# A change to a kernel

A Trainium2 kernel in raw Bass. Each change is traced through the code before it is run; then its result is given, and at the end why.

## The inputs

From the reference program:

~~~python
kernel_name = 'mk_rec_standalone_d1_rec_r8_ea7a4e'
_drawn_inputs = setup_inputs
def setup_inputs(seed: int=0):
    np.random.seed(seed)
    _w = jnp.asarray
    def _rec_inputs():
        import jax
        import jax.numpy as jnp
        _rk = jax.random.key(seed)
        r_input = -0.000520686 + 1.00062 * jax.random.normal(jax.random.fold_in(_rk, 1), (512, 64, 16), jnp.float32)
        return r_input
    r_input = _rec_inputs()
    def _L0_rec_setup():
        import jax, jax.numpy as jnp
        import numpy as np
        BATCH, FIELDS, EMBED = (256, 64, 16)
        LAYERS = [128, 128, 128]
        key = jax.random.key(seed)
        ks = jax.random.split(key, 7)
        inp = {'input': jax.random.normal(ks[0], (BATCH, FIELDS, EMBED), dtype=jnp.float32)}
        in_ch = [FIELDS * FIELDS, FIELDS * LAYERS[0], FIELDS * LAYERS[1]]
        for i, (cin, cout) in enumerate(zip(in_ch, LAYERS)):
            scale = 1.0 / np.sqrt(cin)
            inp[f'W{i}'] = jax.random.uniform(ks[1 + 2 * i], (cout, cin), jnp.float32, -scale, scale)
            inp[f'b{i}'] = jax.random.uniform(ks[2 + 2 * i], (cout,), jnp.float32, -scale, scale)
        return inp
    _L0_rec_all = _L0_rec_setup()
    _L0_rec_in = {k: v for k, v in _L0_rec_all.items() if k in ('W0', 'b0', 'W1', 'b1', 'W2', 'b2')}
    del _L0_rec_all
    return {'r_input': r_input, 'L0_rec_W0': _L0_rec_in['W0'], 'L0_rec_b0': _L0_rec_in['b0'], 'L0_rec_W1': _L0_rec_in['W1'], 'L0_rec_b1': _L0_rec_in['b1'], 'L0_rec_W2': _L0_rec_in['W2'], 'L0_rec_b2': _L0_rec_in['b2']}
def setup_inputs(seed=0):
    import zlib
    import numpy as np
    out = dict(_drawn_inputs(seed))
    spreads = {}
    factors = {}
    for name, (base, spread) in spreads.items():
        noise = np.random.default_rng([zlib.crc32(name.encode()), seed]).standard_normal(out[name].shape)
        drawn = base * np.exp(spread * noise) if base else spread * noise
        out[name] = jnp.asarray(drawn.astype(out[name].dtype))
    for name, factor in factors.items():
        out[name] = (out[name] * factor).astype(out[name].dtype)
    return out
~~~

## The kernel

This version passes the check below.

~~~python
from contextlib import ExitStack
import concourse.bass as bass
from concourse import mybir
F32 = mybir.dt.float32
F32R = mybir.dt.float32r
ALU = mybir.AluOpType
ACT = mybir.ActivationFunctionType
AX = mybir.AxisListType
B, F, D = 512, 64, 16
O = 128
P = 128
L = 3
TILE_B = P // D
TILES = 4
GROUP = TILES * P
GROUP_B = TILES * TILE_B
GROUPS = B // GROUP_B
QUARTERS = 4
QG = GROUPS // QUARTERS
QB = B // QUARTERS
ZT = F // 4 + 1
ZLAST = F // 2
ZSLOTS = 11
CF = 4
CHUNK = CF * O
CHUNKS = F // CF
YB = 4
HELPED = (1, 4, 6, 9, 12, 14)
HN = len(HELPED)
SUMMED = tuple(c for c in range(CHUNKS) if c not in HELPED)
SN = CF * len(SUMMED)
POOL_STEPS = HN + 1
HSLOTS = 3
LAYER2_AT = 11
def zslot(t):
    return t % ZSLOTS
def zuses(slot):
    return len(range(slot, ZT, ZSLOTS))
def cin_kernel(nc, x, w0, b0, w1, b1, w2, b2, out):
    with ExitStack() as ctx:
        def sb(name, shape, dt=F32):
            return ctx.enter_context(nc.sbuf_tensor(name, shape, dt))
        def ps(name, shape):
            return ctx.enter_context(nc.psum_tensor(name, shape, F32))
        def sem(name):
            return ctx.enter_context(nc.semaphore(name))
        w1h = sb("w1h", [P, CHUNKS, CHUNK], F32R)
        w1l = sb("w1l", [P, CHUNKS, CHUNK], F32R)
        w2t = sb("w2t", [P, F, O])
        gram = sb("gram", [P, F, QB])
        w0s = sb("w0s", [P, ZT, O])
        z = sb("z", [P, ZSLOTS, GROUP])
        xg = sb("xg", [P, GROUP])
        x1h = sb("x1h", [P, GROUP], F32R)
        x1l = sb("x1l", [P, GROUP], F32R)
        x0t = sb("x0t", [P, TILES, F])
        bd = sb("bd", [P, TILES, F, TILE_B])
        acc = sb("acc", [P, 2, CF, O])
        prod = sb("prod", [P, HSLOTS, CF, O])
        pacc = sb("pacc", [P, CF, O])
        fold = sb("fold", [P, 2, O])
        x2 = sb("x2", [P, 2, O])
        ident = sb("ident", [P, P])
        own = sb("own", [P, TILE_B])
        b0c = sb("b0c", [P, 1])
        b2c = sb("b2c", [P, 1])
        b0d = sb("b0d", [P, 1])
        b2d = sb("b2d", [P, 1])
        b1r = sb("b1r", [P, O])
        sums0 = sb("sums0", [P, (GROUPS + 1) * GROUP_B])
        sums1 = sb("sums1", [P, B])
        sums2 = sb("sums2", [P, B])
        w1raw = w2t[:].rearrange("p f o -> p (f o)")
        w2raw = gram[:].rearrange("p f b -> p (f b)")
        w0raw = w2raw[:, 0:F * F]
        w0pair = w2raw[:, F * F:F * F + ZT * P]
        outs = bd[:].rearrange("p t f b -> p (t f b)")[:, 0:(B // P) * L * O].rearrange(
            "p (r n) -> p r n", r=B // P)
        y = [ps(f"y{i}", [P, CHUNK]) for i in range(YB)]
        l0 = ps("l0", [P, GROUP])
        gp = ps("gp", [P, F, TILE_B])
        xt = ps("xt", [P, TILES, F])
        s1 = ps("s1", [P, TILE_B])
        l2 = xt[:].rearrange("p t f -> p (t f)")[:, 0:QB]
        w0_loaded = sem("w0_loaded")
        w1_loaded = sem("w1_loaded")
        w2_loaded = sem("w2_loaded")
        bias_loaded = sem("bias_loaded")
        ones_set = sem("ones_set")
        consts_made = sem("consts_made")
        pair_made = sem("pair_made")
        bias_made = sem("bias_made")
        prep_made = sem("prep_made")
        w1h_made = sem("w1h_made")
        xg_loaded = sem("xg_loaded")
        b_loaded = [sem(f"b_loaded{i}") for i in range(ZSLOTS)]
        z_made = sem("z_made")
        z_used = sem("z_used")
        xt_made = sem("xt_made")
        x0t_made = sem("x0t_made")
        bd_made = sem("bd_made")
        x1h_made = sem("x1h_made")
        x1l_made = sem("x1l_made")
        l0_used = sem("l0_used")
        y_made = sem("y_made")
        y_used = [sem(f"y_used{i}") for i in range(YB)]
        acc_step = sem("acc_step")
        prod_made = sem("prod_made")
        pool_step = sem("pool_step")
        x2_made = sem("x2_made")
        gp_made = sem("gp_made")
        gp_used = sem("gp_used")
        l2_made = sem("l2_made")
        l2_used = sem("l2_used")
        sums_made = sem("sums_made")
        turned = sem("turned")
        outs_made = [sem("outs_made0"), sem("outs_made1")]
        stored = sem("stored")
        W0_STEPS = -(-ZT // 4)
        PREP = [("w0", r, r % YB) for r in range(W0_STEPS)]
        PREP += [("w1", c, c % YB) for c in range(CHUNKS)]
        PREP += [("w2", c, c % YB) for c in range(CHUNKS)]
        def uses(steps, bank):
            return sum(b == bank for _, _, b in steps)
        def z_rows(t):
            return P if t < ZT - 1 else ZLAST
        def tile_added(tile):
            return SN * tile + 2 * SN
        def x2_ready(tile):
            return tile + 3
        def layer2_ready(tile):
            return tile + 3
        def pool_at(tile, step):
            return POOL_STEPS * tile + (POOL_STEPS + 1 + step)
        block = ctx.enter_context(nc.Block())
        @block.sync
        def _(sp):
            def front(n, first):
                if first:
                    rows = x[0:GROUP_B]
                else:
                    rows = x[bass.ds((n % GROUPS) * GROUP_B, GROUP_B), :, :]
                    sp.wait_ge(z_made, ZT * n)
                    sp.wait_ge(xt_made, n)
                for half in range(2):
                    sp.dma_start(xg[half * F:(half + 1) * F, :].rearrange("f (b d) -> f b d", d=D),
                                 rows.rearrange("b f d -> f b d")).then_inc(xg_loaded, 16)
                sp.wait_ge(xg_loaded, 32 * n + 32)
                for t in range(ZT):
                    if t >= ZSLOTS:
                        sp.wait_ge(z_used, ZT * n + (t - ZSLOTS + 1))
                    elif t == 0 and not first:
                        sp.wait_ge(z_used, ZT * n)
                    shift, slot = 2 * t, zslot(t)
                    if t < ZT - 1:
                        for half in range(2):
                            sp.dma_start(z[half * F:(half + 1) * F, slot, :],
                                         xg[shift + half:shift + half + F, :]).then_inc(b_loaded[slot], 16)
                    else:
                        sp.dma_start(z[0:ZLAST, slot, :], xg[shift:shift + ZLAST, :]).then_inc(b_loaded[slot], 32)
            front(0, True)
            with sp.Fori(0, QUARTERS) as q:
                with sp.Fori(0, QG) as i:
                    front(q * QG + i + 1, False)
            for r in range(B // P):
                sp.wait_ge(outs_made[r % 2], r // 2 + 1)
                sp.dma_start(out[r * P:(r + 1) * P, :], outs[:, r, :]).then_inc(stored, 16)
            sp.wait_ge(stored, 16 * (B // P))
        @block.gpsimd
        def _(pool):
            pool.sem_inc(pool_step, POOL_STEPS + 1)
            pool.sem_inc(x2_made, 2)
            nc.gpsimd.memset(ident[:], 0.0)
            nc.gpsimd.memset(own[:], 1.0).then_inc(ones_set, 1)
            pool.wait_ge(ones_set, 1)
            nc.gpsimd.affine_select(out=ident[:], in_=ident[:], compare_op=ALU.not_equal, fill=1.0, base=0,
                                    pattern=[[-1, P]], channel_multiplier=1).then_inc(ones_set, 1)
            nc.gpsimd.affine_select(out=own[:], in_=own[:], compare_op=ALU.is_ge, fill=0.0, base=0,
                                    pattern=[[-D, TILE_B]], channel_multiplier=1).then_inc(ones_set, 1)
            pool.wait_ge(ones_set, 3)
            nc.gpsimd.affine_select(out=own[:], in_=own[:], compare_op=ALU.is_ge, fill=0.0, base=D - 1,
                                    pattern=[[D, TILE_B]], channel_multiplier=-1).then_inc(consts_made, 1)
            def product(n, t):
                slot, rows = zslot(t), z_rows(t)
                of_group = len(range(slot, ZT, ZSLOTS))
                pool.wait_ge(b_loaded[slot], 32 * (of_group * n + t // ZSLOTS + 1))
                nc.gpsimd.tensor_tensor(z[0:rows, slot, :], z[0:rows, slot, :], xg[0:rows, :],
                                        ALU.mult).then_inc(z_made, 1)
            def add_products(tile, h):
                pool.wait_ge(prod_made, HN * tile + (HN + h + 1))
                pool.wait_ge(pool_step, pool_at(tile, h - 1))
                if h == 1:
                    nc.gpsimd.tensor_tensor(pacc[:], prod[:, 0], prod[:, 1], ALU.add).then_inc(pool_step, 1)
                else:
                    nc.gpsimd.tensor_tensor(pacc[:], pacc[:], prod[:, h % HSLOTS], ALU.add).then_inc(pool_step, 1)
            def combine(tile, j):
                pool.wait_ge(acc_step, tile_added(tile))
                pool.wait_ge(pool_step, pool_at(tile, HN - 1))
                nc.gpsimd.tensor_tensor(pacc[:], pacc[:], acc[:, j % 2], ALU.add).then_inc(pool_step, 1)
                pool.wait_ge(pool_step, pool_at(tile, HN))
                nc.gpsimd.tensor_tensor(fold[:], pacc[:, 0:2], pacc[:, 2:4], ALU.add).then_inc(pool_step, 1)
                pool.wait_ge(pool_step, pool_at(tile, HN + 1))
                pool.wait_ge(gp_made, layer2_ready(tile - 2))
                nc.gpsimd.tensor_tensor(x2[:, j % 2], fold[:, 0], fold[:, 1], ALU.add).then_inc(x2_made, 1)
            for t in range(ZT):
                product(0, t)
            with pool.Fori(0, QUARTERS) as q:
                with pool.Fori(0, QG) as i:
                    n = q * QG + i
                    ahead = list(range(ZT))
                    for j in range(TILES):
                        tile = n * TILES + j
                        for h in range(1, HN):
                            add_products(tile, h)
                            if h in (2, 3, 4) and len(ahead) > ZT - ZSLOTS:
                                product(n + 1, ahead.pop(0))
                        combine(tile, j)
                    for t in ahead:
                        product(n + 1, t)
        @block.scalar
        def _(act):
            act.sem_inc(gp_used, 1)
            act.sem_inc(prod_made, HN)
            act.dma_start(w0raw, w0).then_inc(w0_loaded, 16)
            act.dma_start(b0c[:], b0.rearrange("(p a) -> p a", a=1)).then_inc(bias_loaded, 16)
            act.dma_start(b2c[:], b2.rearrange("(p a) -> p a", a=1)).then_inc(bias_loaded, 16)
            act.dma_start(b1r[:], b1.rearrange("(a o) -> a o", a=1).to_broadcast((P, O))).then_inc(bias_loaded, 16)
            act.dma_start(w1raw, w1).then_inc(w1_loaded, 16)
            def front(n):
                act.wait_ge(xt_made, n + 1)
                act.wait_ge(acc_step, tile_added(n * TILES - 1))
                act.wait_ge(prod_made, HN * TILES * n + HN)
                nc.scalar.copy(x0t[:], xt[:]).then_inc(x0t_made, 1)
                act.wait_ge(z_used, ZT * n + ZT)
                nc.scalar.activation(x1h[:], l0[:], ACT.Identity, bias=b0c[:, 0:1]).then_inc(x1h_made, 1)
            def layer2_out(tile, i, j):
                act.wait_ge(gp_made, layer2_ready(tile))
                nc.scalar.copy(gram[:, :, bass.ds(i * GROUP_B + j * TILE_B, TILE_B)], gp[:])
                nc.scalar.copy(sums1[:, bass.ds(tile * TILE_B, TILE_B)], s1[:]).then_inc(gp_used, 1)
            def multiply(tile, j, c):
                h = HELPED.index(c)
                act.wait_ge(y_made, CHUNKS * tile + c + 1)
                before = (h - HSLOTS) % HN
                act.wait_ge(pool_step, pool_at(tile, max(before, 1) - (POOL_STEPS if h < HSLOTS else 0)))
                for k in range(CF):
                    f = CF * c + k
                    last = nc.scalar.activation(prod[:, h % HSLOTS, k, :], y[c % YB][:, k * O:(k + 1) * O],
                                                ACT.Copy, scale=x0t[:, j, f:f + 1])
                last.then_inc(prod_made, 1)
            act.wait_ge(bias_loaded, 48)
            for k, (what, r, bank) in enumerate(PREP):
                if what == "w1" and r == 0:
                    act.dma_start(w2raw, w2).then_inc(w2_loaded, 16)
                    front(0)
                act.wait_ge(prep_made, k + 1)
                if what == "w0" and r < W0_STEPS - 1:
                    nc.scalar.copy(w0s[:, 4 * r:4 * r + 4, :], y[bank][:].rearrange("p (t o) -> p t o", o=O)) \
                        .then_inc(y_used[bank], 1)
                elif what == "w0":
                    nc.scalar.copy(w0s[0:ZLAST, ZT - 1, :], y[bank][0:ZLAST, 0:O]).then_inc(y_used[bank], 1)
                elif what == "w1":
                    nc.scalar.copy(w1h[:, r, :], y[bank][:]).then_inc(w1h_made, 1)
                else:
                    nc.scalar.copy(w2t[:, CF * r:CF * r + CF, :], y[bank][:].rearrange("p (f o) -> p f o", o=O)) \
                        .then_inc(y_used[bank], 1)
            act.wait_ge(bias_made, 1)
            with act.Fori(0, QUARTERS) as q:
                with act.Fori(0, QG) as i:
                    n = q * QG + i
                    act.wait_ge(x0t_made, n + 1)
                    for j in range(TILES):
                        tile = n * TILES + j
                        for c in range(CHUNKS):
                            if c in HELPED:
                                multiply(tile, j, c)
                            if c == LAYER2_AT and j > 0:
                                layer2_out(tile - 1, i, j - 1)
                    front(n + 1)
                    layer2_out(n * TILES + TILES - 1, i, TILES - 1)
                act.wait_ge(l2_made, q + 1)
                nc.scalar.activation(sums2[:, bass.ds(q * QB, QB)], l2, ACT.Identity,
                                     bias=b2d[:, 0:1]).then_inc(l2_used, 1)
            for r in range(0, B // P, 2):
                act.wait_ge(turned, r + 1)
                nc.scalar.copy(outs[:, r, :], y[r][:, 0:L * O]).then_inc(outs_made[0], 1)
        @block.vector
        def _(dve):
            dve.sem_inc(acc_step, SN)
            dve.wait_ge(w0_loaded, 16)
            for s in range(F // 2 + 1):
                to = s * F
                if s == 0:
                    nc.vector.tensor_copy(w0pair[:, 0:F], w0raw[:, 0:F * F:F + 1])
                    continue
                whole = F - s if s < F // 2 else ZLAST
                a = w0raw[:, s:s + (whole - 1) * (F + 1) + 1:F + 1]
                b = w0raw[:, s * F:s * F + (whole - 1) * (F + 1) + 1:F + 1]
                last = nc.vector.tensor_tensor(w0pair[:, to:to + whole], a, b, ALU.add)
                if s < F // 2:
                    r = F - s
                    a = w0raw[:, r * F:r * F + (s - 1) * (F + 1) + 1:F + 1]
                    b = w0raw[:, r:r + (s - 1) * (F + 1) + 1:F + 1]
                    last = nc.vector.tensor_tensor(w0pair[:, to + r:to + F], a, b, ALU.add)
            last.then_inc(pair_made, 1)
            dve.wait_ge(bias_loaded, 48)
            nc.vector.tensor_scalar(b0d[:], b0c[:], float(D), None, ALU.mult)
            nc.vector.tensor_scalar(b2d[:], b2c[:], float(D), None, ALU.mult).then_inc(bias_made, 1)
            def own_rows(n, j, first):
                if not first:
                    dve.wait_ge(gp_made, layer2_ready(n * TILES + (j - TILES)))
                shape = [P, F, TILE_B]
                nc.vector.tensor_tensor(bd[:, j], x0t[:, j, :].unsqueeze(2).to_broadcast(shape),
                                        own[:].unsqueeze(1).to_broadcast(shape), ALU.mult).then_inc(bd_made, 1)
            def front(n, first):
                dve.wait_ge(x0t_made, n + 1)
                for j in range(TILES - 1):
                    own_rows(n, j, first)
                dve.wait_ge(x1h_made, n + 1)
                nc.vector.scalar_tensor_tensor(out=x1l[:], in0=l0[:], scalar=b0c[:, 0:1], in1=x1h[:].bitcast(F32),
                                               op0=ALU.add, op1=ALU.subtract).then_inc(x1l_made, 1)
                to = sums0[:, 0:GROUP_B] if first else sums0[:, bass.ds(n * GROUP_B, GROUP_B)]
                nc.vector.tensor_reduce(to, l0[:].rearrange("p (b d) -> p b d", d=D), AX.X,
                                        ALU.add).then_inc(l0_used, 1)
                own_rows(n, TILES - 1, first)
            def add_fields(tile, j, c):
                m = SUMMED.index(c)
                if m == 0:
                    dve.wait_ge(x2_made, x2_ready(tile - 2))
                dve.wait_ge(y_made, CHUNKS * tile + c + 1)
                for k in range(CF):
                    f = CF * c + k
                    to, of = acc[:, j % 2, k, :], y[c % YB][:, k * O:(k + 1) * O]
                    if m > 0 and k % 2 == 0:
                        dve.wait_ge(acc_step, SN * tile + (SN + CF * (m - 1) + k + 2))
                    if m == 0 and k > 0:
                        ins = nc.vector.tensor_scalar(to, of, x0t[:, j, f:f + 1], None, ALU.mult)
                    else:
                        ins = nc.vector.scalar_tensor_tensor(out=to, in0=of, scalar=x0t[:, j, f:f + 1],
                                                             in1=b1r[:] if m == 0 else to,
                                                             op0=ALU.mult, op1=ALU.add)
                    ins.then_inc(acc_step, 1)
            dve.wait_ge(consts_made, 1)
            front(0, True)
            for k, (what, r, bank) in enumerate(PREP):
                if what == "w1":
                    dve.wait_ge(w1h_made, r + 1)
                    nc.vector.tensor_tensor(w1l[:, r, :], y[bank][:], w1h[:, r, :].bitcast(F32),
                                            ALU.subtract).then_inc(y_used[bank], 1)
            with dve.Fori(0, QUARTERS) as q:
                with dve.Fori(0, QG) as i:
                    n = q * QG + i
                    for j in range(TILES):
                        for c in SUMMED:
                            add_fields(n * TILES + j, j, c)
                    front(n + 1, False)
            dve.wait_ge(l0_used, GROUPS + 1)
            nc.vector.tensor_scalar(sums0[:, 0:B], sums0[:, 0:B], b0d[:, 0:1], None, ALU.add).then_inc(sums_made, 1)
            for r in range(1, B // P, 2):
                dve.wait_ge(turned, r + 1)
                nc.vector.tensor_copy(outs[:, r, :], y[r][:, 0:L * O]).then_inc(outs_made[1], 1)
        @block.tensor
        def _(pe):
            pe.sem_inc(gp_made, 2)
            def front(n, first):
                if not first:
                    pe.wait_ge(l0_used, n)
                for t in range(ZT):
                    rows = z_rows(t)
                    pe.wait_ge(z_made, ZT * n + t + 1)
                    nc.tensor.matmul(l0[:], w0s[0:rows, t, :], z[0:rows, zslot(t), :], start=(t == 0),
                                     stop=(t == ZT - 1)).then_inc(z_used, 1)
                    if t == 2:
                        for j in range(TILES):
                            last = nc.tensor.transpose(xt[:, j, :], xg[0:F, j * P:(j + 1) * P], ident[0:F, 0:F])
                        last.then_inc(xt_made, 1)
            def layer2(tile, j):
                pe.wait_ge(x2_made, x2_ready(tile))
                pe.wait_ge(bd_made, tile + 1)
                pe.wait_ge(gp_used, tile + 1)
                nc.tensor.matmul(gp[:].rearrange("p f b -> p (f b)"), x2[:, j % 2],
                                 bd[:, j].rearrange("p f b -> p (f b)"), start=True, stop=True)
                nc.tensor.matmul(s1[:], x2[:, j % 2], own[:], start=True, stop=True).then_inc(gp_made, 1)
            def chunk(tile, j, c):
                before, late = (c - YB) % CHUNKS, c < YB
                if before in HELPED:
                    value = HN * tile + (HN + HELPED.index(before) + 1) - (HN if late else 0)
                    pe.wait_ge(prod_made, value)
                else:
                    value = SN * tile + (SN + CF * SUMMED.index(before) + CF) - (SN if late else 0)
                    pe.wait_ge(acc_step, value)
                cols = slice(j * P, (j + 1) * P)
                nc.tensor.matmul(y[c % YB][:], x1h[:, cols], w1h[:, c, :], start=True, stop=False)
                nc.tensor.matmul(y[c % YB][:], x1h[:, cols], w1l[:, c, :], start=False, stop=False)
                nc.tensor.matmul(y[c % YB][:], x1l[:, cols], w1h[:, c, :], start=False, stop=True) \
                    .then_inc(y_made, 1)
            pe.wait_ge(consts_made, 1)
            for k, (what, r, bank) in enumerate(PREP):
                if (what, r) == ("w0", 0):
                    pe.wait_ge(pair_made, 1)
                if (what, r) == ("w1", 0):
                    for i in range(YB):
                        pe.wait_ge(y_used[i], uses(PREP[:k], i))
                    front(0, True)
                    pe.wait_ge(w1_loaded, 16)
                if (what, r) == ("w2", 0):
                    pe.wait_ge(w2_loaded, 16)
                if uses(PREP[:k], bank):
                    pe.wait_ge(y_used[bank], uses(PREP[:k], bank))
                if what == "w0":
                    for t in range(4 * r, min(4 * r + 4, ZT)):
                        rows = z_rows(t)
                        last = nc.tensor.transpose(y[bank][0:rows, (t % 4) * O:(t % 4 + 1) * O],
                                                   w0pair[:, t * P:t * P + rows], ident[:])
                else:
                    raw = (w1raw if what == "w1" else w2raw).rearrange("o (h f) -> o f h", f=F)
                    for k4 in range(CF):
                        last = nc.tensor.transpose(y[bank][:, k4 * O:(k4 + 1) * O], raw[:, CF * r + k4, :], ident[:])
                last.then_inc(prep_made, 1)
            for i in range(YB):
                pe.wait_ge(y_used[i], uses(PREP, i))
            with pe.Fori(0, QUARTERS) as q:
                with pe.Fori(0, QG) as i:
                    n = q * QG + i
                    pe.wait_ge(x1h_made, n + 1)
                    pe.wait_ge(x1l_made, n + 1)
                    for j in range(TILES):
                        for c in range(CHUNKS):
                            chunk(n * TILES + j, j, c)
                            if c == LAYER2_AT and j > 0:
                                layer2(n * TILES + j - 1, j - 1)
                    front(n + 1, False)
                    layer2(n * TILES + TILES - 1, TILES - 1)
                pe.wait_ge(gp_used, q * (QG * TILES) + QG * TILES + 1)
                pe.wait_ge(x0t_made, q * QG + QG + 1)
                for f in range(F):
                    last = nc.tensor.matmul(l2, w2t[:, f, :], gram[:, f, :], start=(f == 0), stop=(f == F - 1))
                last.then_inc(l2_made, 1)
            pe.wait_ge(sums_made, 1)
            pe.wait_ge(l2_used, QUARTERS)
            for r in range(B // P):
                for k, sums in enumerate((sums0, sums1, sums2)):
                    last = nc.tensor.transpose(y[r][:, k * O:(k + 1) * O], sums[:, r * P:(r + 1) * P], ident[:])
                last.then_inc(turned, 1)
_INS = ["r_input", "L0_rec_W0", "L0_rec_b0", "L0_rec_W1", "L0_rec_b1", "L0_rec_W2", "L0_rec_b2"]
_OUTS = [((B, L * O), "float32")]
def kernel(**inputs):
    import numpy as _np
    import concourse.bacc as _bacc
    from concourse import mybir as _mybir
    from concourse.bass_utils import run_bass_kernel_spmd as _run
    nc = _bacc.Bacc("TRN2", target_bir_lowering=False, num_devices=1)
    arrays, args = {}, []
    for name in _INS:
        a = _np.ascontiguousarray(inputs[name])
        arrays[f"in_{name}_dram"] = a
        args.append(nc.dram_tensor(f"in_{name}_dram", a.shape, _mybir.dt.from_np(a.dtype), kind="ExternalInput").ap())
    for i, (shape, dtype) in enumerate(_OUTS):
        dt = _mybir.dt.from_np(_np.dtype(dtype))
        args.append(nc.dram_tensor(f"out_{i}_dram", shape, dt, kind="ExternalOutput").ap())
    cin_kernel(nc, *args)
    r = _run(nc, [arrays], core_ids=[0])
    got = tuple(r.results[0][f"out_{i}_dram"] for i in range(len(_OUTS)))
    return got[0]
~~~

## The check

Each version is built for the chip and then run in the instruction-level simulator with its race detector on. The run must end, and the outputs must be finite and agree with the reference within bounds. A version can fail by a data race, a semaphore race, a deadlock, NaN or inf, wrong values, a read of memory that it has not written, or a refusal by the build. The simulator fills memory that was never written with NaN and refuses most reads of bytes that still belong to an earlier tile.

## Change 1, to the kernel above

~~~diff
--- before.py
+++ after.py
@@ -20,18 +20,24 @@
 QB = B // QUARTERS
 ZT = F // 4 + 1
 ZLAST = F // 2
-ZSLOTS = 11
+ZSLOTS = 8
 CF = 4
 CHUNK = CF * O
 CHUNKS = F // CF
 YB = 4
-HELPED = (1, 4, 6, 9, 12, 14)
+HELPED = (2, 6, 10, 14)
 HN = len(HELPED)
 SUMMED = tuple(c for c in range(CHUNKS) if c not in HELPED)
 SN = CF * len(SUMMED)
+HSLOTS = 2
 POOL_STEPS = HN + 1
-HSLOTS = 3
-LAYER2_AT = 11
+LAYER2_AT = 12
+QUARTER_AT = CHUNKS + 3
+AHEAD_AT = [10 + t * 44 // (ZT - 1) for t in range(ZT)]
+TURN_AT = 30
+SPLIT_AT = AHEAD_AT[-1] + 1
+W2_AT = 8
+PRODUCTS_IN = (5, 5, 5, 2)
 def zslot(t):
     return t % ZSLOTS
 def zuses(slot):
@@ -54,7 +60,7 @@
         x1h = sb("x1h", [P, GROUP], F32R)
         x1l = sb("x1l", [P, GROUP], F32R)
         x0t = sb("x0t", [P, TILES, F])
-        bd = sb("bd", [P, TILES, F, TILE_B])
+        bd = sb("bd", [P, 2, F, TILE_B])
         acc = sb("acc", [P, 2, CF, O])
         prod = sb("prod", [P, HSLOTS, CF, O])
         pacc = sb("pacc", [P, CF, O])
@@ -67,20 +73,20 @@
         b0d = sb("b0d", [P, 1])
         b2d = sb("b2d", [P, 1])
         b1r = sb("b1r", [P, O])
-        sums0 = sb("sums0", [P, (GROUPS + 1) * GROUP_B])
+        sums0 = sb("sums0", [P, B])
         sums1 = sb("sums1", [P, B])
-        sums2 = sb("sums2", [P, B])
+        sums2 = sb("sums2", [P, QB + B])
         w1raw = w2t[:].rearrange("p f o -> p (f o)")
         w2raw = gram[:].rearrange("p f b -> p (f b)")
         w0raw = w2raw[:, 0:F * F]
         w0pair = w2raw[:, F * F:F * F + ZT * P]
-        outs = bd[:].rearrange("p t f b -> p (t f b)")[:, 0:(B // P) * L * O].rearrange(
+        outs = z[:].rearrange("p t n -> p (t n)")[:, 0:(B // P) * L * O].rearrange(
             "p (r n) -> p r n", r=B // P)
         y = [ps(f"y{i}", [P, CHUNK]) for i in range(YB)]
         l0 = ps("l0", [P, GROUP])
-        gp = ps("gp", [P, F, TILE_B])
+        gp = ps("gp", [P, F * TILE_B])
         xt = ps("xt", [P, TILES, F])
-        s1 = ps("s1", [P, TILE_B])
+        s1 = ps("s1", [P, CHUNK])
         l2 = xt[:].rearrange("p t f -> p (t f)")[:, 0:QB]
         w0_loaded = sem("w0_loaded")
         w1_loaded = sem("w1_loaded")
@@ -92,6 +98,8 @@
         bias_made = sem("bias_made")
         prep_made = sem("prep_made")
         w1h_made = sem("w1h_made")
+        w2_turned = sem("w2_turned")
+        w2_kept = sem("w2_kept")
         xg_loaded = sem("xg_loaded")
         b_loaded = [sem(f"b_loaded{i}") for i in range(ZSLOTS)]
         z_made = sem("z_made")
@@ -119,7 +127,6 @@
         W0_STEPS = -(-ZT // 4)
         PREP = [("w0", r, r % YB) for r in range(W0_STEPS)]
         PREP += [("w1", c, c % YB) for c in range(CHUNKS)]
-        PREP += [("w2", c, c % YB) for c in range(CHUNKS)]
         def uses(steps, bank):
             return sum(b == bank for _, _, b in steps)
         def z_rows(t):
@@ -132,6 +139,14 @@
             return tile + 3
         def pool_at(tile, step):
             return POOL_STEPS * tile + (POOL_STEPS + 1 + step)
+        FIRST, LAST = slice(0, TILES - 1), slice(TILES - 1, TILES)
+        def columns(tiles):
+            return slice(tiles.start * P, tiles.stop * P)
+        def groups(engine, body):
+            body(0, "first")
+            with engine.Fori(1, GROUPS - 1) as n:
+                body(n, "inner")
+            body(GROUPS - 1, "last")
         block = ctx.enter_context(nc.Block())
         @block.sync
         def _(sp):
@@ -139,7 +154,7 @@
                 if first:
                     rows = x[0:GROUP_B]
                 else:
-                    rows = x[bass.ds((n % GROUPS) * GROUP_B, GROUP_B), :, :]
+                    rows = x[bass.ds(n * GROUP_B, GROUP_B), :, :]
                     sp.wait_ge(z_made, ZT * n)
                     sp.wait_ge(xt_made, n)
                 for half in range(2):
@@ -149,8 +164,8 @@
                 for t in range(ZT):
                     if t >= ZSLOTS:
                         sp.wait_ge(z_used, ZT * n + (t - ZSLOTS + 1))
-                    elif t == 0 and not first:
-                        sp.wait_ge(z_used, ZT * n)
+                    elif not first:
+                        sp.wait_ge(z_used, ZT * (n - 1) + (max(range(zslot(t), ZT, ZSLOTS)) + 1))
                     shift, slot = 2 * t, zslot(t)
                     if t < ZT - 1:
                         for half in range(2):
@@ -159,9 +174,8 @@
                     else:
                         sp.dma_start(z[0:ZLAST, slot, :], xg[shift:shift + ZLAST, :]).then_inc(b_loaded[slot], 32)
             front(0, True)
-            with sp.Fori(0, QUARTERS) as q:
-                with sp.Fori(0, QG) as i:
-                    front(q * QG + i + 1, False)
+            with sp.Fori(1, GROUPS) as n:
+                front(n, False)
             for r in range(B // P):
                 sp.wait_ge(outs_made[r % 2], r // 2 + 1)
                 sp.dma_start(out[r * P:(r + 1) * P, :], outs[:, r, :]).then_inc(stored, 16)
@@ -193,50 +207,94 @@
                     nc.gpsimd.tensor_tensor(pacc[:], prod[:, 0], prod[:, 1], ALU.add).then_inc(pool_step, 1)
                 else:
                     nc.gpsimd.tensor_tensor(pacc[:], pacc[:], prod[:, h % HSLOTS], ALU.add).then_inc(pool_step, 1)
-            def combine(tile, j):
+            def combine(tile, slot):
                 pool.wait_ge(acc_step, tile_added(tile))
                 pool.wait_ge(pool_step, pool_at(tile, HN - 1))
-                nc.gpsimd.tensor_tensor(pacc[:], pacc[:], acc[:, j % 2], ALU.add).then_inc(pool_step, 1)
+                nc.gpsimd.tensor_tensor(pacc[:], pacc[:], acc[:, slot], ALU.add).then_inc(pool_step, 1)
                 pool.wait_ge(pool_step, pool_at(tile, HN))
                 nc.gpsimd.tensor_tensor(fold[:], pacc[:, 0:2], pacc[:, 2:4], ALU.add).then_inc(pool_step, 1)
                 pool.wait_ge(pool_step, pool_at(tile, HN + 1))
                 pool.wait_ge(gp_made, layer2_ready(tile - 2))
-                nc.gpsimd.tensor_tensor(x2[:, j % 2], fold[:, 0], fold[:, 1], ALU.add).then_inc(x2_made, 1)
+                nc.gpsimd.tensor_tensor(x2[:, slot], fold[:, 0], fold[:, 1], ALU.add).then_inc(x2_made, 1)
+            def body(n, kind):
+                ahead = iter(range(ZT))
+                for j in range(TILES):
+                    tile = n * TILES + j
+                    mine = PRODUCTS_IN[j] if kind != "last" else 0
+                    for _ in range(min(mine, 2)):
+                        product(n + 1, next(ahead))
+                    if kind != "first" or j > 0:
+                        combine(tile - 1, (j - 1) % 2)
+                    for h in range(1, HN):
+                        if 2 + h <= mine:
+                            product(n + 1, next(ahead))
+                        add_products(tile, h)
             for t in range(ZT):
                 product(0, t)
-            with pool.Fori(0, QUARTERS) as q:
-                with pool.Fori(0, QG) as i:
-                    n = q * QG + i
-                    ahead = list(range(ZT))
-                    for j in range(TILES):
-                        tile = n * TILES + j
-                        for h in range(1, HN):
-                            add_products(tile, h)
-                            if h in (2, 3, 4) and len(ahead) > ZT - ZSLOTS:
-                                product(n + 1, ahead.pop(0))
-                        combine(tile, j)
-                    for t in ahead:
-                        product(n + 1, t)
+            groups(pool, body)
+            combine(GROUPS * TILES - 1, 1)
         @block.scalar
         def _(act):
             act.sem_inc(gp_used, 1)
             act.sem_inc(prod_made, HN)
+            def load(to, of, loaded):
+                part = F * O // 8
+                for k in range(8):
+                    act.dma_start(to[:, k * part:(k + 1) * part], of[:, k * part:(k + 1) * part]).then_inc(loaded, 16)
             act.dma_start(w0raw, w0).then_inc(w0_loaded, 16)
             act.dma_start(b0c[:], b0.rearrange("(p a) -> p a", a=1)).then_inc(bias_loaded, 16)
             act.dma_start(b2c[:], b2.rearrange("(p a) -> p a", a=1)).then_inc(bias_loaded, 16)
             act.dma_start(b1r[:], b1.rearrange("(a o) -> a o", a=1).to_broadcast((P, O))).then_inc(bias_loaded, 16)
-            act.dma_start(w1raw, w1).then_inc(w1_loaded, 16)
-            def front(n):
+            load(w1raw, w1, w1_loaded)
+            def fields(n, tiles, first):
                 act.wait_ge(xt_made, n + 1)
-                act.wait_ge(acc_step, tile_added(n * TILES - 1))
-                act.wait_ge(prod_made, HN * TILES * n + HN)
-                nc.scalar.copy(x0t[:], xt[:]).then_inc(x0t_made, 1)
-                act.wait_ge(z_used, ZT * n + ZT)
-                nc.scalar.activation(x1h[:], l0[:], ACT.Identity, bias=b0c[:, 0:1]).then_inc(x1h_made, 1)
-            def layer2_out(tile, i, j):
+                if not first:
+                    act.wait_ge(acc_step, tile_added((n - 1) * TILES + (tiles.stop - 1)))
+                    act.wait_ge(prod_made, HN * TILES * n - HN * TILES + HN * (tiles.stop + 1))
+                nc.scalar.copy(x0t[:, tiles, :], xt[:, tiles, :]).then_inc(x0t_made, 1)
+            def upper(n, tiles, first):
+                if tiles == FIRST:
+                    act.wait_ge(z_used, ZT * n + ZT)
+                elif not first:
+                    act.wait_ge(y_made, CHUNKS * TILES * n)
+                nc.scalar.activation(x1h[:, columns(tiles)], l0[:, columns(tiles)], ACT.Identity,
+                                     bias=b0c[:, 0:1]).then_inc(x1h_made, 1)
+            def layer2_out(tile, to):
                 act.wait_ge(gp_made, layer2_ready(tile))
-                nc.scalar.copy(gram[:, :, bass.ds(i * GROUP_B + j * TILE_B, TILE_B)], gp[:])
-                nc.scalar.copy(sums1[:, bass.ds(tile * TILE_B, TILE_B)], s1[:]).then_inc(gp_used, 1)
+                nc.scalar.copy(gram[:, :, bass.ds(to, TILE_B)], gp[:].rearrange("p (f b) -> p f b", f=F))
+                nc.scalar.copy(sums1[:, bass.ds(tile * TILE_B, TILE_B)], s1[:, 0:TILE_B]).then_inc(gp_used, 1)
+            def quarter_out(q):
+                act.wait_ge(l2_made, q)
+                nc.scalar.activation(sums2[:, bass.ds(q * QB, QB)], l2, ACT.Identity,
+                                     bias=b2d[:, 0:1]).then_inc(l2_used, 1)
+            def w2_out(c):
+                act.wait_ge(w2_turned, c + 1)
+                nc.scalar.copy(w2t[:, CF * c:CF * c + CF, :], (gp, s1)[c % 2][:].rearrange("p (f o) -> p f o", o=O)) \
+                    .then_inc(w2_kept, 1)
+            def body(n, kind):
+                act.wait_ge(x0t_made, 2 * n + 1)
+                for e in range(TILES * CHUNKS):
+                    j, c = divmod(e, CHUNKS)
+                    tile = n * TILES + j
+                    if e == 1 and kind != "first":
+                        upper(n, LAST, False)
+                    if e == 7 and kind != "first":
+                        fields(n, LAST, False)
+                    if e == CHUNKS * (TILES - 1):
+                        act.wait_ge(x0t_made, 2 * n + 2)
+                    if c in HELPED:
+                        multiply(tile, j, c)
+                    if kind == "first" and W2_AT <= e - 1 < W2_AT + CHUNKS:
+                        w2_out(e - 1 - W2_AT)
+                    if c == LAYER2_AT + 1 and (kind != "first" or j > 0):
+                        before = (n * TILES + (j - 1) + QG * TILES) % (QG * TILES) if kind != "first" else j - 1
+                        layer2_out(tile - 1, before * TILE_B)
+                    if e == QUARTER_AT + 1 and kind == "inner":
+                        with act.If_eq(act.to_reg(n % QG), 0):
+                            quarter_out(n // QG)
+                    if e == SPLIT_AT and kind != "last":
+                        upper(n + 1, FIRST, False)
+                        fields(n + 1, FIRST, False)
             def multiply(tile, j, c):
                 h = HELPED.index(c)
                 act.wait_ge(y_made, CHUNKS * tile + c + 1)
@@ -250,36 +308,22 @@
             act.wait_ge(bias_loaded, 48)
             for k, (what, r, bank) in enumerate(PREP):
                 if what == "w1" and r == 0:
-                    act.dma_start(w2raw, w2).then_inc(w2_loaded, 16)
-                    front(0)
+                    load(w2raw, w2, w2_loaded)
+                    for tiles in (FIRST, LAST):
+                        fields(0, tiles, True)
+                        upper(0, tiles, True)
                 act.wait_ge(prep_made, k + 1)
                 if what == "w0" and r < W0_STEPS - 1:
                     nc.scalar.copy(w0s[:, 4 * r:4 * r + 4, :], y[bank][:].rearrange("p (t o) -> p t o", o=O)) \
                         .then_inc(y_used[bank], 1)
                 elif what == "w0":
                     nc.scalar.copy(w0s[0:ZLAST, ZT - 1, :], y[bank][0:ZLAST, 0:O]).then_inc(y_used[bank], 1)
-                elif what == "w1":
+                else:
                     nc.scalar.copy(w1h[:, r, :], y[bank][:]).then_inc(w1h_made, 1)
-                else:
-                    nc.scalar.copy(w2t[:, CF * r:CF * r + CF, :], y[bank][:].rearrange("p (f o) -> p f o", o=O)) \
-                        .then_inc(y_used[bank], 1)
             act.wait_ge(bias_made, 1)
-            with act.Fori(0, QUARTERS) as q:
-                with act.Fori(0, QG) as i:
-                    n = q * QG + i
-                    act.wait_ge(x0t_made, n + 1)
-                    for j in range(TILES):
-                        tile = n * TILES + j
-                        for c in range(CHUNKS):
-                            if c in HELPED:
-                                multiply(tile, j, c)
-                            if c == LAYER2_AT and j > 0:
-                                layer2_out(tile - 1, i, j - 1)
-                    front(n + 1)
-                    layer2_out(n * TILES + TILES - 1, i, TILES - 1)
-                act.wait_ge(l2_made, q + 1)
-                nc.scalar.activation(sums2[:, bass.ds(q * QB, QB)], l2, ACT.Identity,
-                                     bias=b2d[:, 0:1]).then_inc(l2_used, 1)
+            groups(act, body)
+            layer2_out(GROUPS * TILES - 1, (QG * TILES - 1) * TILE_B)
+            quarter_out(QUARTERS)
             for r in range(0, B // P, 2):
                 act.wait_ge(turned, r + 1)
                 nc.scalar.copy(outs[:, r, :], y[r][:, 0:L * O]).then_inc(outs_made[0], 1)
@@ -305,23 +349,21 @@
             dve.wait_ge(bias_loaded, 48)
             nc.vector.tensor_scalar(b0d[:], b0c[:], float(D), None, ALU.mult)
             nc.vector.tensor_scalar(b2d[:], b2c[:], float(D), None, ALU.mult).then_inc(bias_made, 1)
-            def own_rows(n, j, first):
-                if not first:
-                    dve.wait_ge(gp_made, layer2_ready(n * TILES + (j - TILES)))
+            def own_rows(tile, j):
+                dve.wait_ge(gp_made, layer2_ready(tile - 2))
                 shape = [P, F, TILE_B]
-                nc.vector.tensor_tensor(bd[:, j], x0t[:, j, :].unsqueeze(2).to_broadcast(shape),
+                nc.vector.tensor_tensor(bd[:, j % 2], x0t[:, j, :].unsqueeze(2).to_broadcast(shape),
                                         own[:].unsqueeze(1).to_broadcast(shape), ALU.mult).then_inc(bd_made, 1)
-            def front(n, first):
-                dve.wait_ge(x0t_made, n + 1)
-                for j in range(TILES - 1):
-                    own_rows(n, j, first)
-                dve.wait_ge(x1h_made, n + 1)
-                nc.vector.scalar_tensor_tensor(out=x1l[:], in0=l0[:], scalar=b0c[:, 0:1], in1=x1h[:].bitcast(F32),
-                                               op0=ALU.add, op1=ALU.subtract).then_inc(x1l_made, 1)
-                to = sums0[:, 0:GROUP_B] if first else sums0[:, bass.ds(n * GROUP_B, GROUP_B)]
+            def lower(n, tiles):
+                dve.wait_ge(x1h_made, 2 * n + (1 if tiles == FIRST else 2))
+                cols = columns(tiles)
+                nc.vector.scalar_tensor_tensor(out=x1l[:, cols], in0=l0[:, cols], scalar=b0c[:, 0:1],
+                                               in1=x1h[:, cols].bitcast(F32), op0=ALU.add,
+                                               op1=ALU.subtract).then_inc(x1l_made, 1)
+            def sum_elements(n):
+                to = sums0[:, bass.ds(n * GROUP_B, GROUP_B)]
                 nc.vector.tensor_reduce(to, l0[:].rearrange("p (b d) -> p b d", d=D), AX.X,
                                         ALU.add).then_inc(l0_used, 1)
-                own_rows(n, TILES - 1, first)
             def add_fields(tile, j, c):
                 m = SUMMED.index(c)
                 if m == 0:
@@ -339,21 +381,32 @@
                                                              in1=b1r[:] if m == 0 else to,
                                                              op0=ALU.mult, op1=ALU.add)
                     ins.then_inc(acc_step, 1)
+            def body(n, kind):
+                dve.wait_ge(x0t_made, 2 * n + 1)
+                for e in range(TILES * CHUNKS):
+                    j, c = divmod(e, CHUNKS)
+                    if e == 2 and kind != "first":
+                        lower(n, LAST)
+                        sum_elements(n)
+                    if e == CHUNKS * (TILES - 1):
+                        dve.wait_ge(x0t_made, 2 * n + 2)
+                    if c in SUMMED:
+                        add_fields(n * TILES + j, j, c)
+                    if c == 5:
+                        own_rows(n * TILES + j, j)
+                    if e == SPLIT_AT and kind != "last":
+                        lower(n + 1, FIRST)
             dve.wait_ge(consts_made, 1)
-            front(0, True)
+            lower(0, FIRST)
+            lower(0, LAST)
+            sum_elements(0)
             for k, (what, r, bank) in enumerate(PREP):
                 if what == "w1":
                     dve.wait_ge(w1h_made, r + 1)
                     nc.vector.tensor_tensor(w1l[:, r, :], y[bank][:], w1h[:, r, :].bitcast(F32),
                                             ALU.subtract).then_inc(y_used[bank], 1)
-            with dve.Fori(0, QUARTERS) as q:
-                with dve.Fori(0, QG) as i:
-                    n = q * QG + i
-                    for j in range(TILES):
-                        for c in SUMMED:
-                            add_fields(n * TILES + j, j, c)
-                    front(n + 1, False)
-            dve.wait_ge(l0_used, GROUPS + 1)
+            groups(dve, body)
+            dve.wait_ge(l0_used, GROUPS)
             nc.vector.tensor_scalar(sums0[:, 0:B], sums0[:, 0:B], b0d[:, 0:1], None, ALU.add).then_inc(sums_made, 1)
             for r in range(1, B // P, 2):
                 dve.wait_ge(turned, r + 1)
@@ -361,25 +414,33 @@
         @block.tensor
         def _(pe):
             pe.sem_inc(gp_made, 2)
-            def front(n, first):
-                if not first:
-                    pe.wait_ge(l0_used, n)
-                for t in range(ZT):
-                    rows = z_rows(t)
-                    pe.wait_ge(z_made, ZT * n + t + 1)
-                    nc.tensor.matmul(l0[:], w0s[0:rows, t, :], z[0:rows, zslot(t), :], start=(t == 0),
-                                     stop=(t == ZT - 1)).then_inc(z_used, 1)
-                    if t == 2:
-                        for j in range(TILES):
-                            last = nc.tensor.transpose(xt[:, j, :], xg[0:F, j * P:(j + 1) * P], ident[0:F, 0:F])
-                        last.then_inc(xt_made, 1)
-            def layer2(tile, j):
+            def layer0(n, t):
+                rows = z_rows(t)
+                pe.wait_ge(z_made, ZT * n + t + 1)
+                nc.tensor.matmul(l0[:], w0s[0:rows, t, :], z[0:rows, zslot(t), :], start=(t == 0),
+                                 stop=(t == ZT - 1)).then_inc(z_used, 1)
+            def turn_fields():
+                for j in range(TILES):
+                    last = nc.tensor.transpose(xt[:, j, :], xg[0:F, j * P:(j + 1) * P], ident[0:F, 0:F])
+                last.then_inc(xt_made, 1)
+            def turn_w2(c):
+                if c >= 2:
+                    pe.wait_ge(w2_kept, c - 1)
+                for k in range(CF):
+                    last = nc.tensor.transpose((gp, s1)[c % 2][:, k * O:(k + 1) * O],
+                                               w2raw.rearrange("o (h f) -> o f h", f=F)[:, CF * c + k, :], ident[:])
+                last.then_inc(w2_turned, 1)
+            def quarter(q):
+                pe.wait_ge(gp_used, q * (QG * TILES) + 1)
+                for f in range(F):
+                    last = nc.tensor.matmul(l2, w2t[:, f, :], gram[:, f, :], start=(f == 0), stop=(f == F - 1))
+                last.then_inc(l2_made, 1)
+            def layer2(tile, slot):
                 pe.wait_ge(x2_made, x2_ready(tile))
                 pe.wait_ge(bd_made, tile + 1)
                 pe.wait_ge(gp_used, tile + 1)
-                nc.tensor.matmul(gp[:].rearrange("p f b -> p (f b)"), x2[:, j % 2],
-                                 bd[:, j].rearrange("p f b -> p (f b)"), start=True, stop=True)
-                nc.tensor.matmul(s1[:], x2[:, j % 2], own[:], start=True, stop=True).then_inc(gp_made, 1)
+                nc.tensor.matmul(gp[:], x2[:, slot], bd[:, slot].rearrange("p f b -> p (f b)"), start=True, stop=True)
+                nc.tensor.matmul(s1[:, 0:TILE_B], x2[:, slot], own[:], start=True, stop=True).then_inc(gp_made, 1)
             def chunk(tile, j, c):
                 before, late = (c - YB) % CHUNKS, c < YB
                 if before in HELPED:
@@ -400,10 +461,10 @@
                 if (what, r) == ("w1", 0):
                     for i in range(YB):
                         pe.wait_ge(y_used[i], uses(PREP[:k], i))
-                    front(0, True)
-                    pe.wait_ge(w1_loaded, 16)
-                if (what, r) == ("w2", 0):
-                    pe.wait_ge(w2_loaded, 16)
+                    for t in range(ZT):
+                        layer0(0, t)
+                    turn_fields()
+                    pe.wait_ge(w1_loaded, 16 * 8)
                 if uses(PREP[:k], bank):
                     pe.wait_ge(y_used[bank], uses(PREP[:k], bank))
                 if what == "w0":
@@ -412,33 +473,45 @@
                         last = nc.tensor.transpose(y[bank][0:rows, (t % 4) * O:(t % 4 + 1) * O],
                                                    w0pair[:, t * P:t * P + rows], ident[:])
                 else:
-                    raw = (w1raw if what == "w1" else w2raw).rearrange("o (h f) -> o f h", f=F)
+                    raw = w1raw.rearrange("o (h f) -> o f h", f=F)
                     for k4 in range(CF):
                         last = nc.tensor.transpose(y[bank][:, k4 * O:(k4 + 1) * O], raw[:, CF * r + k4, :], ident[:])
                 last.then_inc(prep_made, 1)
             for i in range(YB):
                 pe.wait_ge(y_used[i], uses(PREP, i))
-            with pe.Fori(0, QUARTERS) as q:
-                with pe.Fori(0, QG) as i:
-                    n = q * QG + i
-                    pe.wait_ge(x1h_made, n + 1)
-                    pe.wait_ge(x1l_made, n + 1)
-                    for j in range(TILES):
-                        for c in range(CHUNKS):
-                            chunk(n * TILES + j, j, c)
-                            if c == LAYER2_AT and j > 0:
-                                layer2(n * TILES + j - 1, j - 1)
-                    front(n + 1, False)
-                    layer2(n * TILES + TILES - 1, TILES - 1)
-                pe.wait_ge(gp_used, q * (QG * TILES) + QG * TILES + 1)
-                pe.wait_ge(x0t_made, q * QG + QG + 1)
-                for f in range(F):
-                    last = nc.tensor.matmul(l2, w2t[:, f, :], gram[:, f, :], start=(f == 0), stop=(f == F - 1))
-                last.then_inc(l2_made, 1)
+            def body(n, kind):
+                for e in range(TILES * CHUNKS):
+                    j, c = divmod(e, CHUNKS)
+                    tile = n * TILES + j
+                    if c == 0 and j in (0, TILES - 1):
+                        pe.wait_ge(x1h_made, 2 * n + (2 if j else 1))
+                        pe.wait_ge(x1l_made, 2 * n + (2 if j else 1))
+                    chunk(tile, j, c)
+                    if kind == "first" and W2_AT <= e < W2_AT + CHUNKS:
+                        if e == W2_AT:
+                            pe.wait_ge(w2_loaded, 16 * 8)
+                        turn_w2(e - W2_AT)
+                    if c == LAYER2_AT and (kind != "first" or j > 0):
+                        if kind == "first" and j == 1:
+                            pe.wait_ge(w2_kept, CHUNKS)
+                        layer2(tile - 1, (j - 1) % 2)
+                    if e == QUARTER_AT and kind == "inner":
+                        with pe.If_eq(pe.to_reg(n % QG), 0):
+                            quarter(n // QG)
+                    if kind != "last":
+                        if e == AHEAD_AT[0]:
+                            pe.wait_ge(l0_used, n + 1)
+                        if e in AHEAD_AT:
+                            layer0(n + 1, AHEAD_AT.index(e))
+                        if e == TURN_AT:
+                            turn_fields()
+            groups(pe, body)
+            layer2(GROUPS * TILES - 1, 1)
+            quarter(QUARTERS)
             pe.wait_ge(sums_made, 1)
             pe.wait_ge(l2_used, QUARTERS)
             for r in range(B // P):
-                for k, sums in enumerate((sums0, sums1, sums2)):
+                for k, sums in enumerate((sums0[:], sums1[:], sums2[:, QB:QB + B])):
                     last = nc.tensor.transpose(y[r][:, k * O:(k + 1) * O], sums[:, r * P:(r + 1) * P], ident[:])
                 last.then_inc(turned, 1)
 _INS = ["r_input", "L0_rec_W0", "L0_rec_b0", "L0_rec_W1", "L0_rec_b1", "L0_rec_W2", "L0_rec_b2"]
~~~

### Trace

1. Hunks in order.
   - Constants: ZSLOTS 8, `HELPED = (2, 6, 10, 14)` (HN 4, SN 48, POOL_STEPS 5), HSLOTS 2, and new schedule points.
   - Buffers: `bd` has 2 slots, `sums0` shrinks, `sums2` grows by QB, `outs` aliases `z`, and `s1` is 512 wide.
   - New semaphores `w2_turned` and `w2_kept`; the w2 entries leave PREP; `groups()` runs body 0, `Fori(1, 15)`, then body 15.
   - SP: a z slot is reused once its last use is past.
   - Pool: `combine(tile-1)` moves to the start of the next tile, with products spread (5,5,5,2).
   - ACT: eight-part loads; `fields`/`upper` split into FIRST (tiles 0-2) and LAST (tile 3); w2 evacuated in body 0; quarters under `If_eq`.
   - DVE: `lower`, `sum_elements`, and `own_rows` at c==5.
   - PE: layer 0 spread over AHEAD_AT, `turn_fields` at e=30, `turn_w2` through `gp`/`s1`, `quarter` at e=19.

2. Space. `z` falls from 22 to 16 KiB and `bd` from 8 to 4 KiB, while `sums2` gains 512 B, so SBUF shrinks. PSUM holds four `y`, `l0`, `gp`, `xt` and `s1` at one bank each: eight. `outs` needs 4*384=1536 of the 4096 columns of `z`.

3. Is `prod` with two slots overwritten early? `pool_at(t,s)=5t+6+s`. Tile t adds three add steps and two combine steps, which is 5. For h=0, `before`=2 and the wait is 5t+3, the tile t-1 h=2 add that read slot 0. For h=1 it is 5t+4, the h=3 add. For h=2 and h=3 it is `pool_at(t,1)`, the add of both slots. Every slot's reader is covered.

4. `combine` moved. `combine(tile-1, (j-1) % 2)` at j=0 gives slot 1, and tile 4n-1 is odd. It waits `acc_step` for 48*(tile-1)+96, which is tile-1 complete. DVE's m==0 wait, `x2_made >= tile+1`, is met by `combine(tile-2)`, so `acc` is read before reuse. The next tile's h=1 add waits `pool_at(t,0)`=5t+6, reached by the fold of tile t-1, so `pacc` is free.

5. z slots. Slot 0 serves t=0,8,16. For group n, t=0 waits `17*(n-1)+17`, so all of the prior layer 0 is read. t=8 waits 17n+1. `product` expects 32*(3n+t//8+1) in slot 0 and 32*(2n+...) elsewhere, matching the loads. `xg` is rewritten after `z_made >= 17n` and `xt_made >= n`. That covers Pool, the DMA reads that products waited for, and the transposes.

6. Can layer 0 ahead deadlock? AHEAD_AT is 10,12,15,18,21,23,26,29,32,34,37,40,43,45,48,51,54.
   - Product 2 follows `combine(4n-1)`, and PE asks for it at e=15.
   - Product 7 follows `combine(4n)`, which needs tile 4n's sums; PE asks at e=29.
   - Product 10 follows the h=3 add of tile 1 (chunk e=30); PE asks at e=37.
   - Product 15 follows the h=3 add of tile 2 (e=46); PE asks at e=51.
   - Product 16 needs `layer0(8)` at e=32 to free slot 0.
   Each dependency points to an earlier PE event, so there is no cycle.

7. `l0` reuse. PE at e=10 waits `l0_used >= n+1`. DVE raises it in `sum_elements(n)` at e=2, after `lower(n, LAST)`, which waits x1h 2n+2. ACT makes that at e=1 after `y_made >= 64n`, already met by group n-1. Closed.

8. `x1h` FIRST is rewritten at ACT e=55. Are chunks of tiles 0-2 still reading it? ACT's multiply at e=54 waited for that chunk in `y_made`, and matmuls complete in program order. `lower(n+1, FIRST)` follows through `x1h_made`. LAST waits for all 64 chunks. In body n PE waits 2n+1, and 2n+2 at j=3, matching two increments per group.

9. `x0t`. For `fields(n+1, FIRST)`, `tile_added(4n+2)` and `prod_made >= 16n+16` mean tile 4n+2 is finished (4*(4n+2)+8). For LAST, 16n+4 means tile 4n-1 is finished. `own_rows` reads at c==5, before that tile's final `acc_step` on the FIFO DVE. Closed.

10. The `xt` bank is the suspicious one, because PE's `x0t_made` wait before layer-2 quarters is gone and `turn_fields` has none. At e=7 ACT reads `xt` LAST. PE's chunk e=18 (c=2, before 14) waits `prod_made` for tile 0 h=3, which ACT issues after e=7, so `quarter` at e=19 is ordered after that read. ACT reads `l2` at e=20. PE's chunk e=30 (c=14, before 10) waits the multiply of e=26, so `turn_fields` follows. At the end, body 15's e=7 read is likewise behind later chunk waits.

11. Quarters. `gp_used >= 16q+1` means tile 16q-1 is out, evacuated at ACT e=13 of n=4,8,12. ACT's quarter out at e=20 waits `l2_made >= q`; the next gram write is e=29. `sums2` gets columns 128q for q=1..4, read back as `sums2[:, QB:QB + B]`. At n=4, `before` for j=0 is (16-1+16)%16=15. The final wait of 65 is met by tile 63.

12. w2 in body 0. `turn_w2(c)` waits `w2_kept >= c-1`, so the same bank's copy c-2 is finished. ACT copies at e=9..24. PE e=10's turn needs ACT's e=9 copy; ACT e=10's multiply needs a chunk queued before that turn. `layer2` first runs at e=28 after `w2_kept` 16, and `gram` (aliasing `w2raw`) is written at e=29. `w2t` aliases `w1raw`, whose last transpose ACT awaited through `prep_made`. Eight loads and `16 * 8` agree.

13. `bd` with two slots: `gp_made >= tile+1` is `layer2(tile-2)`, with the initial 2 covering tiles 0 and 1. `x2` uses the same readiness. `gp`/`s1` are guarded by `gp_used >= tile+1`.

14. Prologue bank sharing. ACT runs FIRST then LAST back to back; DVE starts `lower(0, FIRST)` at `x1h_made` 1 while ACT may reach `upper(0, LAST)`. Both read bank `l0`, at disjoint columns, unordered. The Trainium skill, under PSUM, states that on silicon two engines on one bank and quadrant collide even for two reads. No byte is written there: PE's next `l0` write waits `l0_used`. In steady state this pair is ordered: ACT's e=1 wait `y_made >= 64n` includes chunk e=63, which needs DVE's c=11 sums, after `lower` at e=55. Whether the simulator's detector counts two reads of a bank is not settled by the printed lines. This stays open as the main risk.

15. End. `outs` in `z` is written after `turned`, which PE raises long after every layer-0 read. The final `y` transposes wait `sums_made` (DVE's readers done) and `l2_used` 4 (ACT's done). `sums0` is exactly B wide, and no group 16 is summed now.

16. Legality. Operands keep their engines; GpSimd touches SBUF only. DRAM slices of 1024 columns tile 8192. `If_eq`, `to_reg` and `n // QG` are builder calls that the Trainium skill does not describe; nothing printed shows a misuse.

17. Weighing. No overwrite, count mismatch or cycle was found. The riskiest new access, PE reusing `xt` without `x0t_made`, is closed by `pe.wait_ge(prod_made, value)` in `chunk`. The prologue read/read sharing of `l0` is only a possible bank conflict, so a pass is the forecast, with B as the main alternative.

Verdict before the run: it passes the check (chance of passing: 77 in 100).

### Result

The version failed with a data race.

~~~text
PsumBankConflict: PSUM bank conflict (core 0): DVE READ(l0) and the earlier Activation READ(l0) both use PSUM bank 4, partitions 0-31, and nothing orders them: the earlier instruction is Activation instruction #29 and engine DVE is only synchronized with Activation instructions through #27.
Prior Instruction I-725 : ACT Activation out=[dt.float32r@x1h_set+384:[[512, 128], [1, 128]]] in=[dt.float32@l0_set+384:[[512, 128], [1, 128]], dt.float32@b0c_set:[[1, 128], [1, 1]], 1, 0] func=ActivationFunctionType.Identity  update:S[x1h_made]++1
Current Instruction I-1433 : DVE TensorScalarPtr wait:S[x1h_made]>=1 out=[dt.float32r@x1l_set:[[512, 128], [1, 384]]] in=[dt.float32@l0_set:[[512, 128], [1, 384]], dt.float32@b0c_set:[[1, 128], [1, 1]], dt.float32@x1h_set:[[512, 128], [1, 384]]] op0=AluOpType.add reverse0=False op1=AluOpType.subtract reverse1=False apply_transpose=False is_tensor_scalar_addr=False is_scalar_tensor_tensor=True is_tensor_tensor_scan=False negate_second_output=False  update:S[x1l_made]++1
~~~

## Trying a fix

Step 14 already found this fault. Its two prologue readers of `l0` are the message's pair: Activation #29 is `upper(0, LAST)`, columns from 384, and the DVE instruction is `lower(0, FIRST)`, whose wait `x1h_made>=1` covers Activation only through #27. DVE must wait for count 2.

~~~diff
--- before.py
+++ after.py
@@ -398,4 +398,5 @@
                         lower(n + 1, FIRST)
             dve.wait_ge(consts_made, 1)
+            dve.wait_ge(x1h_made, 2)
             lower(0, FIRST)
             lower(0, LAST)
~~~

Count 2 arrives only when `upper(0, LAST)` is complete, so ACT has left `l0` before DVE enters. ACT waits only for `xt_made` and `z_used` there, never for DVE, so no cycle arises and no count changes. Later groups are ordered by `y_made >= 64n`. The remaining risk is a fault hidden behind this early stop, in the `If_eq` quarters or the reuse of `xt`; the recount found none, so a pass is favoured. Chance of passing: 85 in 100.

The patched version passed the check.

The run confirms that ordering the two `l0` readers clears the reported conflict and that no further fault showed in the simulator; the patched version was not run on a chip. It cures the fault, giving up the overlap of `lower(0, FIRST)` with the prologue's second `xt` copy. "DVE must wait for count 2" is too strong: an ACT wait for `x1l_made` 1 before `upper(0, LAST, True)` would also order them.

## Why change 1 failed

The deciding rule is from the Trainium skill's PSUM page: ScalarE and VectorE accesses to one bank and 32-partition quadrant must be ordered, even read against read and at disjoint columns. Before the change, one `activation` read all of `l0` before it raised `x1h_made`, so DVE came after it. A chip is exposed too: the page reports `PSUM_COLLISION` and mostly wrong data for such reads when they overlap. This kernel on a chip: not run.

The trace in hindsight. Step 14 found the exact pair, then left it open: "Whether the simulator's detector counts two reads of a bank is not settled by the printed lines." That doubt should have weighed against the version: the check fails any data race, and the skill page cited in the same step counts two reads as a collision. "No byte is written there" was therefore no defence.

Step 17 then called the pair "only a possible bank conflict". The missing order is certain from the printed code: in `upper(0, LAST, True)` the `elif not first:` skips the only wait. A checker of ordering needs no actual overlap in time.

Step 14's account of the steady state holds: chunk e=63 waits for DVE's c=11 sums at e=59, after `lower` at e=55. Steps 10 and 11, on `xt` and the quarters, hold as well, and the patched version passed with those lines unchanged.

To carry over. When one evacuation of a PSUM bank is split into parts that signal separately, check in the prologue as well as the loop that the first engine's later part is ordered against the other engine's read of the earlier part; on trn2, reads by two different engines at disjoint columns of one bank and quadrant still need an order between them.
